# Weight-product prologue: high-part matmuls issued ahead of the low parts, with the first weight split shared between two engines

A Trainium2 kernel in raw Bass, reviewed for correctness before it was run.

## The reference

~~~python
import numpy as np
import jax
import jax.numpy as jnp
def _softmax(x, axis=-1):
    return jax.nn.softmax(x, axis=axis)
def _gelu(x):
    return jax.nn.gelu(x, approximate=True)
def _silu(x):
    return jax.nn.silu(x)
def _sigmoid(x):
    return jax.nn.sigmoid(x)
def _layernorm(x, axis=-1, eps=1e-5):
    m = jnp.mean(x, axis=axis, keepdims=True)
    v = jnp.var(x, axis=axis, keepdims=True)
    return (x - m) / jnp.sqrt(v + eps)
def _scatter_add(tgt, idx, src, axis=0):
    return tgt.at[idx].add(src)
def _segment_sum(src, seg, n):
    return jax.ops.segment_sum(src, seg, n)
kernel_name = 'mk_adj_seq_d1_adj_512_ac7c18'
def setup_inputs(seed: int = 0):
    np.random.seed(seed)
    _w = jnp.asarray
    def _rec_inputs():
        import jax
        import jax.numpy as jnp
        _gk = jax.random.key(seed)
        x = 7.22e-05 + 1 * jax.random.normal(jax.random.fold_in(_gk, 1), (32, 512, 512), jnp.float32)
        _w = (1.0 + jnp.arange(512, dtype=jnp.float32)) ** -0.5
        _w = _w / _w.mean()
        _pij = jnp.clip(0.0078125 * _w[:, None] * _w[None, :], 0.0, 1.0)
        _a = jax.random.uniform(jax.random.fold_in(_gk, 2), (32, 512, 512)) < _pij
        adj = _a.astype(jnp.int32)
        return x, adj
    x, adj = _rec_inputs()
    def _L0_gnn_setup():
        import jax, jax.numpy as jnp
        import numpy as np
        import math
        D = 512
        B, L = (8, 2048)
        EPS = 1e-05
        def layer_norm(y, gamma, beta):
            mu = jnp.mean(y, axis=-1, keepdims=True)
            var = jnp.mean(jnp.square(y - mu), axis=-1, keepdims=True)
            return (y - mu) * jax.lax.rsqrt(var + EPS) * gamma + beta
        key = jax.random.key(seed)
        ks = jax.random.split(key, 8)
        s = 1.0 / math.sqrt(D)
        x = jax.random.normal(ks[0], (B, L, D), dtype=jnp.float32)
        adj = jax.random.randint(ks[1], (B, L, L), 0, 2, dtype=jnp.int32)
        Wq = jax.random.normal(ks[2], (D, D), dtype=jnp.float32) * s
        Wk = jax.random.normal(ks[3], (D, D), dtype=jnp.float32) * s
        Wv = jax.random.normal(ks[4], (D, D), dtype=jnp.float32) * s
        Wo = jax.random.normal(ks[5], (D, D), dtype=jnp.float32) * s
        bo = jnp.zeros((D,), dtype=jnp.float32)
        gamma = jnp.ones((D,), dtype=jnp.float32)
        beta = jnp.zeros((D,), dtype=jnp.float32)
        return {'x': x, 'adj': adj, 'Wq': Wq, 'Wk': Wk, 'Wv': Wv, 'Wo': Wo, 'bo': bo, 'gamma': gamma, 'beta': beta}
    _L0_gnn_all = _L0_gnn_setup()
    _L0_gnn_in = {k: v for k, v in _L0_gnn_all.items() if k in ('Wq', 'Wk', 'Wv', 'Wo', 'bo', 'gamma', 'beta', )}
    del _L0_gnn_all
    return {
        "x": x,
        "adj": adj,
        "L0_gnn_Wq": _L0_gnn_in["Wq"],
        "L0_gnn_Wk": _L0_gnn_in["Wk"],
        "L0_gnn_Wv": _L0_gnn_in["Wv"],
        "L0_gnn_Wo": _L0_gnn_in["Wo"],
        "L0_gnn_bo": _L0_gnn_in["bo"],
        "L0_gnn_gamma": _L0_gnn_in["gamma"],
        "L0_gnn_beta": _L0_gnn_in["beta"],
    }
def reference(x, adj, L0_gnn_Wq, L0_gnn_Wk, L0_gnn_Wv, L0_gnn_Wo, L0_gnn_bo, L0_gnn_gamma, L0_gnn_beta):
    import jax
    import jax.numpy as jnp
    def _L0_gnn_ref(x, adj, Wq, Wk, Wv, Wo, bo, gamma, beta):
        import jax, jax.numpy as jnp
        import numpy as np
        import math
        D = 512
        B, L = (8, 2048)
        EPS = 1e-05
        def layer_norm(y, gamma, beta):
            mu = jnp.mean(y, axis=-1, keepdims=True)
            var = jnp.mean(jnp.square(y - mu), axis=-1, keepdims=True)
            return (y - mu) * jax.lax.rsqrt(var + EPS) * gamma + beta
        d_out = Wq.shape[1]
        scale = 1.0 / math.sqrt(d_out)
        Q = x @ Wq
        K = x @ Wk
        V = x @ Wv
        sc = jnp.einsum('bld,bmd->blm', Q, K) * scale
        mask = adj == 0
        sc = jnp.where(mask, -jnp.inf, sc)
        all_inf = jnp.all(mask, axis=-1, keepdims=True)
        sc = jnp.where(all_inf, 0.0, sc)
        w = jax.nn.softmax(sc, axis=-1)
        out = jnp.einsum('blm,bmd->bld', w, V)
        y = x + out @ Wo + bo
        return layer_norm(y, gamma, beta)
    x = _L0_gnn_ref(x, adj, L0_gnn_Wq, L0_gnn_Wk, L0_gnn_Wv, L0_gnn_Wo, L0_gnn_bo, L0_gnn_gamma, L0_gnn_beta)
    return x
_drawn_inputs = setup_inputs
def setup_inputs(seed=0):
    import zlib
    import numpy as np
    out = dict(_drawn_inputs(seed))
    spreads = {'L0_gnn_bo': (0.0, 0.1), 'L0_gnn_gamma': (1.0, 0.2), 'L0_gnn_beta': (0.0, 0.1)}
    factors = {}
    for name, (base, spread) in spreads.items():
        noise = np.random.default_rng([zlib.crc32(name.encode()), seed]).standard_normal(out[name].shape)
        drawn = base * np.exp(spread * noise) if base else spread * noise
        out[name] = jnp.asarray(drawn.astype(out[name].dtype))
    for name, factor in factors.items():
        out[name] = (out[name] * factor).astype(out[name].dtype)
    return out
~~~

## The kernel before

This version passed the check below.

~~~python
from contextlib import ExitStack
import concourse.bass as bass
from concourse import mybir
F32 = mybir.dt.float32
F32R = mybir.dt.float32r
I32 = mybir.dt.int32
ALU = mybir.AluOpType
ACT = mybir.ActivationFunctionType
P = 128
EPS = 1e-5
MASKED = -(2.0 ** 126)
def graph_attention(nc, xT, x, adj, wqT, wkT, wvT, wo, bo, gamma, beta, out):
    B, L, D = x.shape
    C = D // P
    R = L // P
    assert L == D and C == R and B % 2 == 0
    SCALE = float(D) ** -0.5
    STEPS = R
    x_rows = x.rearrange("b (i p) d -> b p i d", p=P)
    adj_rows = adj.rearrange("b (i p) m -> b p i m", p=P)
    out_rows = out.rearrange("b (i p) d -> b p i d", p=P)
    with ExitStack() as ctx:
        def sb(name, shape, dt=F32):
            return ctx.enter_context(nc.sbuf_tensor(name, shape, dt))
        def sem(name):
            return ctx.enter_context(nc.semaphore(name))
        def split_pair(name):
            return sb(name + "_hi", [P, C, D], F32R), sb(name + "_lo", [P, C, D], F32R)
        m_qk = split_pair("m_qk")
        m_vo = split_pair("m_vo")
        x_t = [split_pair(f"x_t{k}") for k in range(2)]
        q_t = split_pair("q_t")
        v = [split_pair(f"v{k}") for k in range(2)]
        p_t = split_pair("p_t")
        x_t_raw = sb("x_t_raw", [P, C, L])
        adj_raw = sb("adj_raw", [P, R, L], I32)
        mask_add = sb("mask_add", [P, R, L])
        probs = sb("probs", [P, R, L])
        resid = [sb(f"resid{k}", [P, R, D]) for k in range(2)]
        y = [sb(f"y{k}", [P, R, D]) for k in range(2)]
        gamma_bc = sb("gamma_bc", [P, D])
        beta_bc = sb("beta_bc", [P, D])
        bo_bc = sb("bo_bc", [P, D])
        ident = sb("ident", [P, P])
        neg_max = sb("neg_max", [P, 2, R])
        row_sum = sb("row_sum", [P, 2, R])
        row_inv = sb("row_inv", [P, 2, R])
        stats = sb("stats", [P, 2, R, 6])
        mean_var = sb("mean_var", [P, 2, R, 2])
        var_eps = sb("var_eps", [P, 2, R])
        rstd = sb("rstd", [P, 2, R])
        neg_mean_rstd = sb("neg_mean_rstd", [P, 2, R])
        neg_mean = sb("neg_mean", [P, 2, R])
        minus_half = sb("minus_half", [P, R])
        minus_one = sb("minus_one", [P, R])
        eps = sb("eps", [P, R])
        wait_slot = sb("wait_slot", [P, 2, R, 2])
        banks = [ctx.enter_context(nc.psum_tensor(f"bank{k}", [P, 512], F32)) for k in range(8)]
        w_loaded = [sem(f"w_loaded{k}") for k in range(2 * C)]
        ln_loaded = sem("ln_loaded")
        xt_loaded = sem("xt_loaded")
        adj_loaded = sem("adj_loaded")
        x_loaded = sem("x_loaded")
        w_hi = sem("w_hi")
        w_lo = sem("w_lo")
        m_ps = sem("m_ps")
        m_hi = sem("m_hi")
        m_lo = sem("m_lo")
        xt_hi = sem("xt_hi")
        xt_lo = sem("xt_lo")
        q_ps = sem("q_ps")
        q_hi = sem("q_hi")
        q_lo = sem("q_lo")
        v_ps = sem("v_ps")
        v_hi = sem("v_hi")
        v_lo = sem("v_lo")
        s_ps = sem("s_ps")
        mask_ready = sem("mask_ready")
        masked = sem("masked")
        exp_done = sem("exp_done")
        pt_ps = sem("pt_ps")
        pt_hi = sem("pt_hi")
        pt_lo = sem("pt_lo")
        o_ps = sem("o_ps")
        inv_ready = sem("inv_ready")
        resid_ready = sem("resid_ready")
        y_ready = sem("y_ready")
        stats_ready = sem("stats_ready")
        moments_ready = sem("moments_ready")
        rstd_step = sem("rstd_step")
        last_var = sem("last_var")
        last_rstd = sem("last_rstd")
        last_scaled = sem("last_scaled")
        last_z = sem("last_z")
        last_out = sem("last_out")
        last_chunk_out = sem("last_chunk_out")
        last_stored = sem("last_stored")
        z_ready = sem("z_ready")
        scaled = sem("scaled")
        out_ready = sem("out_ready")
        stored = sem("stored")
        ident_zero = sem("ident_zero")
        ident_ready = sem("ident_ready")
        const_ready = sem("const_ready")
        w_raw = [resid[0], resid[1], y[0], y[1]]
        w_src = [wqT, wkT, wvT, wo]
        w_part = [v[0], v[1], p_t, q_t]
        early, late = range(C - 2), range(C - 2, C)
        def half_of(group):
            return banks[4 * (group % 2):4 * (group % 2) + 4]
        block = ctx.enter_context(nc.Block())
        @block.sync
        def _(sp):
            def load_xt(b):
                sp.dma_start(x_t_raw[:], xT[b]).then_inc(xt_loaded, 16)
            def load_adj(b):
                sp.dma_start(adj_raw[:], adj_rows[b]).then_inc(adj_loaded, 16)
            def load_x(b, par):
                sp.dma_start(resid[par][:], x_rows[b]).then_inc(x_loaded, 16)
            def store(b, par, first=False):
                if not first:
                    sp.wait_ge(stored, 16 * b)
                sp.wait_ge(out_ready, STEPS * b + STEPS)
                sp.dma_start(out_rows[b], y[par][:]).then_inc(stored, 16)
            def graph(b, par, ahead=2, behind=True, second=False):
                if ahead >= 1:
                    sp.wait_ge(mask_ready, b + 1)
                    load_adj(b + 1)
                    sp.wait_ge(resid_ready, STEPS * b + STEPS)
                    if behind:
                        sp.wait_ge(y_ready, STEPS * b)
                    load_x(b + 1, 1 - par)
                if ahead >= 2:
                    sp.wait_ge(xt_lo, STEPS * b + 2 * STEPS)
                    load_xt(b + 2)
                if behind:
                    store(b - 1, 1 - par, first=second)
            for k in range(2 * C):
                for w in (2 * (k // C), 2 * (k // C) + 1):
                    c = k % C
                    sp.dma_start(w_raw[w][:, c, :], w_src[w][P * c:P * c + P, :]).then_inc(w_loaded[k], 16)
            load_xt(0)
            for row, tile in ((gamma, gamma_bc), (beta, beta_bc), (bo, bo_bc)):
                sp.dma_start(tile[:], row.rearrange("(a d) -> a d", a=1).broadcast_to([P, D])).then_inc(ln_loaded, 16)
            load_adj(0)
            sp.wait_ge(xt_lo, STEPS)
            load_xt(1)
            sp.wait_ge(w_lo, 4 * C)
            load_x(0, 0)
            graph(0, 0, behind=False)
            graph(1, 1, second=True)
            with sp.Fori(2, B - 4, 2) as b:
                graph(b, 0)
                graph(b + 1, 1)
            graph(B - 4, 0)
            graph(B - 3, 1)
            graph(B - 2, 0, ahead=1)
            graph(B - 1, 1, ahead=0)
            for i in range(R):
                if i < R - 1:
                    sp.wait_ge(last_out, i + 1)
                else:
                    sp.wait_ge(last_chunk_out, 1)
                sp.dma_start(out_rows[B - 1][:, i, :], y[1][:, i, :]).then_inc(last_stored, 16)
            sp.wait_ge(stored, 16 * (B - 1))
            sp.wait_ge(last_stored, 16 * R)
        @block.tensor
        def _(pe):
            def product(bank, a, a_cols, b, signal):
                (a_hi, a_lo), (b_hi, b_lo) = a, b
                for c in range(C):
                    pe.matmul(bank[:], a_hi[:, c, a_cols], b_hi[:, c, :], start=(c == 0), stop=False)
                    pe.matmul(bank[:], a_hi[:, c, a_cols], b_lo[:, c, :], start=False, stop=False)
                    last = pe.matmul(bank[:], a_lo[:, c, a_cols], b_hi[:, c, :], start=False, stop=(c == C - 1))
                last.then_inc(signal, 1)
            def cols(k):
                return slice(P * k, P * k + P)
            def scores(b, par, half, first=False, last=False):
                pe.wait_ge(q_lo, STEPS * b + STEPS)
                if last:
                    pe.wait_ge(pt_lo, STEPS * b)
                elif not first:
                    pe.wait_ge(v_lo, STEPS * b + STEPS)
                for i in range(R):
                    product(half_of(half)[i], q_t, cols(i), x_t[par], s_ps)
            def queries(b, par, first=False, chunks=range(C)):
                pe.wait_ge(xt_lo, STEPS * b + STEPS)
                if first:
                    pe.wait_ge(v_lo, STEPS)
                else:
                    pe.wait_ge(y_ready, STEPS * b - STEPS)
                for e in chunks:
                    product(half_of(par)[e], m_qk, cols(e), x_t[par], q_ps)
            def transposes(b, half, last=False):
                if not last:
                    pe.wait_ge(exp_done, STEPS * b + STEPS)
                for i in range(R):
                    if last:
                        pe.wait_ge(exp_done, STEPS * b + i + 1)
                    for j in range(R):
                        done = pe.transpose(half_of(half)[i][:, cols(j)], probs[:, i, cols(j)], ident[:])
                    done.then_inc(pt_ps, 1)
            def values(b, par, half, free=None, chunks=range(R)):
                if free is not None:
                    pe.wait_ge(*free)
                for m in chunks:
                    if free is None and m % 2 == 0:
                        pe.wait_ge(q_lo, STEPS * b + m + 2)
                    product(half_of(half)[m], x_t[par], cols(m), m_vo, v_ps)
            def attend(b, par, half, freed=None):
                p_hi, p_lo = p_t
                v_hi_part, v_lo_part = v[par]
                if freed is None:
                    pe.wait_ge(pt_lo, STEPS * b + STEPS)
                for i in range(R):
                    if freed is not None:
                        pe.wait_ge(pt_lo, STEPS * b + i + 1)
                        pe.wait_ge(freed, STEPS * (B - 1) + i + 1)
                    bank = half_of(half)[i]
                    for j in range(R):
                        if freed is v_lo and i == 0:
                            pe.wait_ge(v_lo, STEPS * b + j + 1)
                        pe.matmul(bank[:], p_hi[:, i, cols(j)], v_hi_part[:, j, :], start=(j == 0), stop=False)
                        pe.matmul(bank[:], p_hi[:, i, cols(j)], v_lo_part[:, j, :], start=False, stop=False)
                        done = pe.matmul(bank[:], p_lo[:, i, cols(j)], v_hi_part[:, j, :], start=False, stop=(j == R - 1))
                    done.then_inc(o_ps, 1)
            for k in range(2):
                (a_hi, a_lo), (b_hi, b_lo) = w_part[2 * k], w_part[2 * k + 1]
                for c in range(C):
                    pe.wait_ge(w_lo, 2 * (C * k + c + 1))
                    for d in range(C):
                        bank = half_of(k)[d]
                        pe.matmul(bank[:], a_hi[:, c, cols(d)], b_hi[:, c, :], start=(c == 0), stop=False)
                        pe.matmul(bank[:], a_hi[:, c, cols(d)], b_lo[:, c, :], start=False, stop=False)
                        done = pe.matmul(bank[:], a_lo[:, c, cols(d)], b_hi[:, c, :], start=False, stop=(c == C - 1))
                        if c == C - 1:
                            done.then_inc(m_ps, 1)
            pe.wait_ge(m_lo, C)
            pe.wait_ge(xt_lo, STEPS)
            for e in range(C):
                product(half_of(0)[e], m_qk, cols(e), x_t[0], q_ps)
            values(0, 0, 1, free=(m_lo, 2 * C))
            pe.wait_ge(ident_ready, 1)
            def graph(b, par, first=False):
                scores(b, par, par, first=first)
                queries(b + 1, 1 - par, first=first)
                transposes(b, par)
                values(b + 1, 1 - par, 1 - par)
                attend(b, par, par)
            graph(0, 0, first=True)
            with pe.Fori(1, B - 3, 2) as b:
                graph(b, 1)
                graph(b + 1, 0)
            graph(B - 3, 1)
            scores(B - 2, 0, 0)
            queries(B - 1, 1, chunks=early)
            transposes(B - 2, 0)
            queries(B - 1, 1, chunks=late)
            attend(B - 2, 0, 1, freed=q_lo)
            scores(B - 1, 1, 0, last=True)
            values(B - 1, 1, 1, free=(y_ready, STEPS * (B - 1)), chunks=early)
            transposes(B - 1, 0, last=True)
            values(B - 1, 1, 1, free=(y_ready, STEPS * (B - 1)), chunks=late)
            attend(B - 1, 1, 1, freed=v_lo)
        @block.scalar
        def _(act):
            def high(dst, src, signal):
                act.activation(dst, src, ACT.Copy).then_inc(signal, 1)
            def split_xt(b, par):
                act.wait_ge(xt_loaded, 16 * b + 16)
                for c in range(C):
                    high(x_t[par][0][:, c, :], x_t_raw[:, c, :], xt_hi)
            def exponentials(b, par, half, first=False):
                if not first:
                    act.wait_ge(pt_ps, STEPS * b)
                for i in range(R):
                    act.wait_ge(masked, STEPS * b + i + 1)
                    act.activation(probs[:, i, :], half_of(half)[i][:], ACT.Exp, bias=neg_max[:, par, i:i + 1],
                                   scale=-1.0, accum_out=row_sum[:, par, i:i + 1]).then_inc(exp_done, 1)
            def normalise(b, par):
                act.wait_ge(rstd_step, 4 * b + 4)
                for i in range(R):
                    act.activation(y[par][:, i, :], y[par][:, i, :], ACT.Identity,
                                   bias=neg_mean_rstd[:, par, i:i + 1], scale=rstd[:, par, i:i + 1]).then_inc(z_ready, 1)
            def high_q(b, par, chunks=range(C)):
                for e in chunks:
                    act.wait_ge(q_ps, STEPS * b + e + 1)
                    high(q_t[0][:, e, :], half_of(par)[e][:], q_hi)
            def high_v(b, par, half, chunks=range(R)):
                for m in chunks:
                    act.wait_ge(v_ps, STEPS * b + m + 1)
                    high(v[par][0][:, m, :], half_of(half)[m][:], v_hi)
            def high_pt(b, half):
                for i in range(R):
                    act.wait_ge(pt_ps, STEPS * b + i + 1)
                    high(p_t[0][:, i, :], half_of(half)[i][:], pt_hi)
            for k in range(2 * C):
                act.wait_ge(w_loaded[k], 32)
                for w in (2 * (k // C), 2 * (k // C) + 1):
                    high(w_part[w][0][:, k % C, :], w_raw[w][:, k % C, :], w_hi)
            for d in range(C):
                act.wait_ge(m_ps, d + 1)
                high(m_qk[0][:, d, :], half_of(0)[d][:], m_hi)
            split_xt(0, 0)
            for d in range(C):
                act.wait_ge(m_ps, C + d + 1)
                high(m_vo[0][:, d, :], half_of(1)[d][:], m_hi)
            high_q(0, 0)
            high_v(0, 0, 1)
            split_xt(1, 1)
            def graph(b, par, ahead=2, behind=True):
                exponentials(b, par, par, first=not behind)
                if behind:
                    normalise(b - 1, 1 - par)
                if ahead < 2:
                    high_q(b + 1, 1 - par, early)
                    high_pt(b, par)
                    high_q(b + 1, 1 - par, late)
                    return
                high_q(b + 1, 1 - par)
                act.wait_ge(s_ps, STEPS * b + STEPS)
                split_xt(b + 2, par)
                high_pt(b, par)
                high_v(b + 1, 1 - par, 1 - par)
            graph(0, 0, behind=False)
            with act.Fori(1, B - 3, 2) as b:
                graph(b, 1)
                graph(b + 1, 0)
            graph(B - 3, 1)
            graph(B - 2, 0, ahead=1)
            exponentials(B - 1, 1, 0)
            normalise(B - 2, 0)
            high_v(B - 1, 1, 1, early)
            high_pt(B - 1, 0)
            high_v(B - 1, 1, 1, late)
            for i in range(R - 1):
                act.wait_ge(last_rstd, i + 1)
                act.wait_ge(last_scaled, i + 1)
                act.activation(y[1][:, i, :], y[1][:, i, :], ACT.Copy, scale=rstd[:, 1, i:i + 1]).then_inc(last_z, 1)
        @block.vector
        def _(dve):
            def low(dst, src, high_part, signal):
                dve.tensor_tensor(dst, src, high_part.bitcast(F32), ALU.subtract).then_inc(signal, 1)
            def split_xt(b, par):
                for c in range(C):
                    dve.wait_ge(xt_hi, STEPS * b + c + 1)
                    low(x_t[par][1][:, c, :], x_t_raw[:, c, :], x_t[par][0][:, c, :], xt_lo)
            def additive_mask(b):
                dve.wait_ge(adj_loaded, 16 * b + 16)
                dve.tensor_scalar(mask_add[:], adj_raw[:], 0.0, MASKED, ALU.is_equal, ALU.mult).then_inc(mask_ready, 1)
            def hold_wait(par, i, use):
                dve.memset(wait_slot[:, par, i, use:use + 1], 0.0)
            def mask_scores(b, par, i, half):
                if i == 0:
                    dve.wait_ge(mask_ready, b + 1)
                dve.wait_ge(s_ps, STEPS * b + i + 1)
                hold_wait(par, i, 0)
                bank = half_of(half)[i]
                dve.tensor_tensor_reduce(bank[:], bank[:], mask_add[:, i, :], -SCALE, 3.0e38, ALU.add, ALU.min,
                                         neg_max[:, par, i:i + 1]).then_inc(masked, 1)
            def moments(b, par, i):
                dve.wait_ge(y_ready, STEPS * b + i + 1)
                dve.bn_stats(stats[:, par, i, :], y[par][:, i, :]).then_inc(stats_ready, 1)
                dve.wait_ge(stats_ready, STEPS * b + i + 1)
                hold_wait(par, i, 1)
                dve.bn_aggr(mean_var[:, par, i, :], stats[:, par, i, :]).then_inc(moments_ready, 1)
            def low_q(b, par, chunks=range(C)):
                for e in chunks:
                    dve.wait_ge(q_hi, STEPS * b + e + 1)
                    low(q_t[1][:, e, :], half_of(par)[e][:], q_t[0][:, e, :], q_lo)
            def low_v(b, par, half, chunks=range(R)):
                for m in chunks:
                    dve.wait_ge(v_hi, STEPS * b + m + 1)
                    low(v[par][1][:, m, :], half_of(half)[m][:], v[par][0][:, m, :], v_lo)
            def low_pt(b, half):
                for i in range(R):
                    dve.wait_ge(pt_hi, STEPS * b + i + 1)
                    low(p_t[1][:, i, :], half_of(half)[i][:], p_t[0][:, i, :], pt_lo)
            def inverse_sums(b, par, reuse=True):
                dve.wait_ge(exp_done, STEPS * b + STEPS)
                dve.reciprocal(row_inv[:, par, :], row_sum[:, par, :]).then_inc(inv_ready, 1)
                dve.wait_ge(inv_ready, b + 1)
                dve.wait_ge(resid_ready, STEPS * b + STEPS)
                if reuse:
                    dve.wait_ge(stored, 16 * b - 16)
            def output(b, par, i, half):
                dve.wait_ge(o_ps, STEPS * b + i + 1)
                dve.scalar_tensor_tensor(y[par][:, i, :], half_of(half)[i][:], row_inv[:, par, i:i + 1],
                                         resid[par][:, i, :], ALU.mult, ALU.add).then_inc(y_ready, 1)
            for k in range(2 * C):
                for w in (2 * (k // C), 2 * (k // C) + 1):
                    dve.wait_ge(w_hi, 2 * k + w % 2 + 1)
                    low(w_part[w][1][:, k % C, :], w_raw[w][:, k % C, :], w_part[w][0][:, k % C, :], w_lo)
            for d in range(C):
                dve.wait_ge(m_hi, d + 1)
                low(m_qk[1][:, d, :], half_of(0)[d][:], m_qk[0][:, d, :], m_lo)
            split_xt(0, 0)
            for d in range(C):
                dve.wait_ge(m_hi, C + d + 1)
                low(m_vo[1][:, d, :], half_of(1)[d][:], m_vo[0][:, d, :], m_lo)
            additive_mask(0)
            low_q(0, 0)
            low_v(0, 0, 1)
            split_xt(1, 1)
            def graph(b, par, ahead=2, behind=True, reuse=True):
                for i in range(R):
                    mask_scores(b, par, i, par)
                    if behind:
                        moments(b - 1, 1 - par, i)
                if ahead >= 2:
                    low_q(b + 1, 1 - par)
                    additive_mask(b + 1)
                    split_xt(b + 2, par)
                    low_pt(b, par)
                    low_v(b + 1, 1 - par, 1 - par)
                else:
                    low_q(b + 1, 1 - par, early)
                    low_pt(b, par)
                    low_q(b + 1, 1 - par, late)
                    additive_mask(b + 1)
                inverse_sums(b, par, reuse)
                for i in range(R):
                    output(b, par, i, par if ahead >= 2 else 1 - par)
            graph(0, 0, behind=False, reuse=False)
            graph(1, 1, reuse=False)
            with dve.Fori(2, B - 2, 2) as b:
                graph(b, 0)
                graph(b + 1, 1)
            graph(B - 2, 0, ahead=1)
            for i in range(R):
                mask_scores(B - 1, 1, i, 0)
                moments(B - 2, 0, i)
            low_v(B - 1, 1, 1, early)
            low_pt(B - 1, 0)
            low_v(B - 1, 1, 1, late)
            inverse_sums(B - 1, 1)
            for i in range(R):
                chunk = y[1][:, i, :]
                output(B - 1, 1, i, 1)
                moments(B - 1, 1, i)
                dve.wait_ge(moments_ready, STEPS * (B - 1) + i + 1)
                dve.scalar_tensor_tensor(chunk, chunk, mean_var[:, 1, i, 0:1], gamma_bc[:],
                                         ALU.subtract, ALU.mult).then_inc(last_scaled, 1)
            dve.wait_ge(last_rstd, R)
            dve.wait_ge(last_scaled, R)
            dve.scalar_tensor_tensor(chunk, chunk, rstd[:, 1, R - 1:R], beta_bc[:],
                                     ALU.mult, ALU.add).then_inc(last_chunk_out, 1)
        @block.gpsimd
        def _(pool):
            pool.memset(minus_half[:], -0.5).then_inc(const_ready, 1)
            pool.memset(minus_one[:], -1.0).then_inc(const_ready, 1)
            pool.memset(eps[:], EPS).then_inc(const_ready, 1)
            pool.memset(ident[:], 0.0).then_inc(ident_zero, 1)
            pool.wait_ge(ident_zero, 1)
            pool.affine_select(out=ident[:], in_=ident[:], compare_op=ALU.not_equal, fill=1.0, base=0,
                               pattern=[[-1, P]], channel_multiplier=1).then_inc(ident_ready, 1)
            pool.wait_ge(const_ready, 3)
            pool.wait_ge(ln_loaded, 48)
            def residual(b, par):
                pool.wait_ge(x_loaded, 16 * b + 16)
                for i in range(R):
                    pool.tensor_tensor(resid[par][:, i, :], resid[par][:, i, :], bo_bc[:], ALU.add).then_inc(resid_ready, 1)
            def deviation(b, par):
                pool.wait_ge(moments_ready, STEPS * b + STEPS)
                pool.tensor_tensor(var_eps[:, par, :], mean_var[:, par, :, 1], eps[:], ALU.add).then_inc(rstd_step, 1)
                pool.wait_ge(rstd_step, 4 * b + 1)
                pool.tensor_tensor(rstd[:, par, :], var_eps[:, par, :], minus_half[:], ALU.pow).then_inc(rstd_step, 1)
                pool.tensor_tensor(neg_mean[:, par, :], mean_var[:, par, :, 0], minus_one[:], ALU.mult).then_inc(rstd_step, 1)
                pool.wait_ge(rstd_step, 4 * b + 3)
                pool.tensor_tensor(neg_mean_rstd[:, par, :], neg_mean[:, par, :], rstd[:, par, :], ALU.mult).then_inc(rstd_step, 1)
            def affine(b, par):
                for i in range(R):
                    pool.wait_ge(z_ready, STEPS * b + i + 1)
                    pool.tensor_tensor(y[par][:, i, :], y[par][:, i, :], gamma_bc[:], ALU.mult).then_inc(scaled, 1)
                for i in range(R):
                    pool.wait_ge(scaled, STEPS * b + i + 1)
                    pool.tensor_tensor(y[par][:, i, :], y[par][:, i, :], beta_bc[:], ALU.add).then_inc(out_ready, 1)
            residual(0, 0)
            with pool.Fori(0, B - 2, 2) as b:
                residual(b + 1, 1)
                deviation(b, 0)
                affine(b, 0)
                residual(b + 2, 0)
                deviation(b + 1, 1)
                affine(b + 1, 1)
            residual(B - 1, 1)
            deviation(B - 2, 0)
            affine(B - 2, 0)
            def last_deviation(i):
                pool.wait_ge(moments_ready, STEPS * (B - 1) + i + 1)
                pool.tensor_tensor(var_eps[:, 1, i:i + 1], mean_var[:, 1, i, 1:2], eps[:, 0:1], ALU.add).then_inc(last_var, 1)
                pool.wait_ge(last_var, i + 1)
                pool.tensor_tensor(rstd[:, 1, i:i + 1], var_eps[:, 1, i:i + 1], minus_half[:, 0:1], ALU.pow).then_inc(last_rstd, 1)
            def last_shift(i):
                pool.wait_ge(last_z, i + 1)
                pool.tensor_tensor(y[1][:, i, :], y[1][:, i, :], beta_bc[:], ALU.add).then_inc(last_out, 1)
            for i in range(R - 1):
                last_deviation(i)
                if i >= 1:
                    last_shift(i - 1)
            last_deviation(R - 1)
            last_shift(R - 2)
def kernel(x, adj, L0_gnn_Wq, L0_gnn_Wk, L0_gnn_Wv, L0_gnn_Wo, L0_gnn_bo, L0_gnn_gamma, L0_gnn_beta):
    import numpy as np
    import concourse.bacc as bacc
    from concourse.bass_utils import run_bass_kernel_spmd
    x = np.asarray(x)
    B, L, D = x.shape
    arrays = {
        "xT": np.ascontiguousarray(x.transpose(0, 2, 1).reshape(B, D // P, P, L).transpose(0, 2, 1, 3)),
        "x": np.ascontiguousarray(x),
        "adj": np.ascontiguousarray(np.asarray(adj)),
        "wqT": np.ascontiguousarray(np.asarray(L0_gnn_Wq).T),
        "wkT": np.ascontiguousarray(np.asarray(L0_gnn_Wk).T),
        "wvT": np.ascontiguousarray(np.asarray(L0_gnn_Wv).T),
        "wo": np.ascontiguousarray(np.asarray(L0_gnn_Wo)),
        "bo": np.ascontiguousarray(np.asarray(L0_gnn_bo)),
        "gamma": np.ascontiguousarray(np.asarray(L0_gnn_gamma)),
        "beta": np.ascontiguousarray(np.asarray(L0_gnn_beta)),
    }
    nc = bacc.Bacc("TRN2", target_bir_lowering=False, num_devices=1)
    args = [nc.dram_tensor(f"in_{n}", a.shape, mybir.dt.from_np(a.dtype), kind="ExternalInput").ap() for n, a in arrays.items()]
    out = nc.dram_tensor("out_y", x.shape, F32, kind="ExternalOutput").ap()
    graph_attention(nc, *args, out)
    r = run_bass_kernel_spmd(nc, [{f"in_{n}": a for n, a in arrays.items()}], core_ids=[0])
    return r.results[0]["out_y"]
~~~

## The change

The prologue forms the two folded weight products from hi/lo float32r splits of the four weight matrices. This version lets the tensor engine start each chunk's hi-by-hi matmuls as soon as the high parts exist, and it waits for the low parts only before the two cross terms. To shorten the first step, the vector engine produces the first high chunk of the second weight itself while the scalar engine produces that of the first. A new semaphore, `w_hi_first`, carries that one result, and the `w_hi` thresholds are renumbered to match.

~~~diff
--- before.py
+++ after.py
@@ -61,8 +61,9 @@
         xt_loaded = sem("xt_loaded")
         adj_loaded = sem("adj_loaded")
         x_loaded = sem("x_loaded")
         w_hi = sem("w_hi")
+        w_hi_first = sem("w_hi_first")
         w_lo = sem("w_lo")
         m_ps = sem("m_ps")
         m_hi = sem("m_hi")
         m_lo = sem("m_lo")
@@ -226,14 +227,17 @@
                     done.then_inc(o_ps, 1)
             for k in range(2):
                 (a_hi, a_lo), (b_hi, b_lo) = w_part[2 * k], w_part[2 * k + 1]
                 for c in range(C):
+                    pe.wait_ge(w_hi, 2 * (C * k + c) + 1)
+                    if k == 0 and c == 0:
+                        pe.wait_ge(w_hi_first, 1)
+                    for d in range(C):
+                        pe.matmul(half_of(k)[d][:], a_hi[:, c, cols(d)], b_hi[:, c, :], start=(c == 0), stop=False)
                     pe.wait_ge(w_lo, 2 * (C * k + c + 1))
                     for d in range(C):
-                        bank = half_of(k)[d]
-                        pe.matmul(bank[:], a_hi[:, c, cols(d)], b_hi[:, c, :], start=(c == 0), stop=False)
-                        pe.matmul(bank[:], a_hi[:, c, cols(d)], b_lo[:, c, :], start=False, stop=False)
-                        done = pe.matmul(bank[:], a_lo[:, c, cols(d)], b_hi[:, c, :], start=False, stop=(c == C - 1))
+                        pe.matmul(half_of(k)[d][:], a_hi[:, c, cols(d)], b_lo[:, c, :], start=False, stop=False)
+                        done = pe.matmul(half_of(k)[d][:], a_lo[:, c, cols(d)], b_hi[:, c, :], start=False, stop=(c == C - 1))
                         if c == C - 1:
                             done.then_inc(m_ps, 1)
             pe.wait_ge(m_lo, C)
             pe.wait_ge(xt_lo, STEPS)
@@ -296,9 +300,10 @@
                     high(p_t[0][:, i, :], half_of(half)[i][:], pt_hi)
             for k in range(2 * C):
                 act.wait_ge(w_loaded[k], 32)
                 for w in (2 * (k // C), 2 * (k // C) + 1):
-                    high(w_part[w][0][:, k % C, :], w_raw[w][:, k % C, :], w_hi)
+                    if (k, w) != (0, 1):
+                        high(w_part[w][0][:, k % C, :], w_raw[w][:, k % C, :], w_hi)
             for d in range(C):
                 act.wait_ge(m_ps, d + 1)
                 high(m_qk[0][:, d, :], half_of(0)[d][:], m_hi)
             split_xt(0, 0)
@@ -386,11 +391,16 @@
             def output(b, par, i, half):
                 dve.wait_ge(o_ps, STEPS * b + i + 1)
                 dve.scalar_tensor_tensor(y[par][:, i, :], half_of(half)[i][:], row_inv[:, par, i:i + 1],
                                          resid[par][:, i, :], ALU.mult, ALU.add).then_inc(y_ready, 1)
+            dve.wait_ge(w_loaded[0], 32)
+            dve.tensor_copy(w_part[1][0][:, 0, :], w_raw[1][:, 0, :]).then_inc(w_hi_first, 1)
             for k in range(2 * C):
                 for w in (2 * (k // C), 2 * (k // C) + 1):
-                    dve.wait_ge(w_hi, 2 * k + w % 2 + 1)
+                    if (k, w) == (0, 1):
+                        dve.wait_ge(w_hi_first, 1)
+                    else:
+                        dve.wait_ge(w_hi, 2 * k + w % 2 + (k == 0))
                     low(w_part[w][1][:, k % C, :], w_raw[w][:, k % C, :], w_part[w][0][:, k % C, :], w_lo)
             for d in range(C):
                 dve.wait_ge(m_hi, d + 1)
                 low(m_qk[1][:, d, :], half_of(0)[d][:], m_qk[0][:, d, :], m_lo)
~~~

## The check

The check is the build for the chip, then a run in the instruction-level simulator with its race detector on. The run must end, and the outputs must be finite and agree with the reference within bounds. The ways it can end:

A. it passes
B. a data race: two accesses to the same memory (SBUF, PSUM or DRAM) that nothing orders, a PSUM bank conflict among them
C. a semaphore race: a wait that different increments can meet, or an increment or clear that is not ordered with a wait and can change what the wait sees
D. deadlock or hang: instructions wait on each other for ever, whether the build finds the cycle, the simulator stops, or the run times out
E. NaN or inf turns up in an output or on the way
F. wrong values: finite, but they differ from the reference by more than the check allows
G. a read of memory that was never written or still holds another tile's data, or an access out of bounds
H. the build refuses the kernel: no space, an operand or instruction that the hardware rules do not allow, or a check of the builder such as low-precision accumulation
I. the chip stops the program with an error

## The review, before the run

**Renumbering of `w_hi` (highest risk).** C = 4, so the split loop runs k = 0..7 with two weights each. ScalarE now skips (0,1) and makes 15 increments.
- Its running values are (0,0)→1, (1,0)→2, (1,1)→3, (2,0)→4, and so on up to (7,3)→15. For k ≥ 1 the value is 2k + w%2.
- VectorE waits on `2 * k + w % 2 + (k == 0)`. This gives 1 for (0,0), 2 for (1,0), 3 for (1,1) and 15 for (7,3), all exact. (0,1) waits on `w_hi_first` instead.
- TensorE waits on `2 * (C * k + c) + 1`. Chunk 0 needs 1 plus `w_hi_first`, chunk 1 needs 3, chunk 4 needs 9 and chunk 7 needs 15. From chunk 1 on, each threshold is the second high part of its chunk, and the last equals the total, so no wait is one short or unreachable.
- `w_hi` has one incrementing engine, as do `w_hi_first` and `w_lo`, so no two engines' increments can meet one wait.

**`w_lo`.** VectorE still runs all 16 `low` calls. TensorE's `2 * (C * k + c + 1)` and SP's `sp.wait_ge(w_lo, 4 * C)` still hold.

**The moved high part.** The `tensor_copy` reads `w_raw[1][:, 0, :]` after `dve.wait_ge(w_loaded[0], 32)`. Two DMAs add 16 each, so 32 means both have fully landed.
- It writes `w_part[1][0][:, 0, :]`, which is the hi tile of `v[1]`.
- The same-engine read in `low` for (0,1) waits on `w_hi_first`, so it does not rely on VectorE program order.
- TensorE's read as `b_hi[:, 0, :]` waits on the same semaphore.
- ScalarE writes other chunks of that tile, so the byte ranges are disjoint.

**Reuse of those buffers.** `resid[1]` is refilled by `load_x` long after `w_lo` reaches 16, and that count covers the copy through `low` (0,1). `v[1]` hi is overwritten by ScalarE only after `v_ps`. TensorE raises `v_ps` after its `w_hi_first` wait and after every weight matmul. `p_t` and `q_t` are likewise rewritten only after later TensorE signals.

**PSUM.** For each k, four accumulation groups are open in four different banks, as before.
- Within each bank the order is unchanged: hi·hi, hi·lo, lo·hi per chunk. `start` is only on c = 0's hi·hi and `stop` only on c = 3's lo·hi.
- One bank holds only one open group, so no `start` clears another group's written bits.
- The k = 1 matmuls use banks 4–7 while ScalarE and VectorE evacuate banks 0–3.
- `m_ps` is raised after the last matmul of each bank. The other matmuls need no signal, because TensorE matmuls complete in program order (the Trainium skill, "TensorE: Matmul & The Clock Gate").

**Deadlock.** VectorE's first copy waits only on a DMA. ScalarE's high parts wait only on DMAs. TensorE waits on both. No weight-phase wait on ScalarE or VectorE depends on TensorE until `m_ps`.

**Dtypes and numerics.** The copy is fp32 into a float32r tile. VectorE already writes float32r tiles in `low`, so the output type is in use on that engine. A rounding different from ScalarE's would be absorbed, because `low` subtracts the high part actually stored. Even an unrounded copy would cost only reduced precision on one 128-row chunk of one weight.

**Build.** One more semaphore makes 54 named ones, below the 256 on the core, of which some are reserved. Two waits ahead of one matmul already occur elsewhere (`m_lo` then `xt_lo`). All operands start at partition 0, so quadrants match. `bank` is no longer assigned in the weight loop and nothing there reads it.

**Later phases.** No line of the per-graph loops or the tail changes, and neither `w_hi` nor `w_hi_first` is used there.

The place that deserves least trust is the special first chunk. The offset `(k == 0)` and the skipped increment must agree across three engines, and the table above shows that they do. The remaining doubt is the float32r `tensor_copy`.

Chances: A 93%, B 2%, C 1%, D 1%, E 0.5%, F 1%, G 0.5%, H 0.8%, I 0.2%.

Forecast: A.

## The result

The version passed the check.

## Which parts matter

Each of these was run through the same check:

- the change without its part at lines 230 to 235 (from `pe.wait_ge(w_lo, 2 * (C * k + c + 1))`) of the kernel before: passed the check
- the change without its part at lines 390 to 392 (from `for k in range(2 * C):`) of the kernel before: read memory that it had not written, or went out of bounds ("RuntimeError: Attempt to read data for sbuf tensor v1_hi (id: 18) accessed memory that's uninitialized")

## Why

The change removes one ScalarE increment of `w_hi` and moves that piece of work to VectorE, so three engines must agree on new counts. They do.

**The moved write.** `if (k, w) != (0, 1):` stops ScalarE from writing `w_part[1][0][:, 0, :]`, chunk 0 of `v1_hi`. VectorE writes it instead, after `dve.wait_ge(w_loaded[0], 32)`, which is the full count of two DMAs. The readers are VectorE's own `low` for (0,1), held by `dve.wait_ge(w_hi_first, 1)`, and TensorE's hi·hi and lo·hi matmuls for k = 0, c = 0, all issued after `pe.wait_ge(w_hi_first, 1)`.

A run decides that the VectorE part is needed. Without it, the check stops with "Attempt to read data for sbuf tensor v1_hi (id: 18) accessed memory that's uninitialized". The counts show the path:
- The old wait for (0,1) was `2 * k + w % 2 + 1`, which is 2.
- With ScalarE's skip kept, `w_hi` reaches 2 when (1,0) is finished, so the wait passes on another piece's increment.
- `low` then reads a chunk that nothing wrote.
- TensorE cannot be the reader in that run, since its `w_hi_first` wait has no incrementer left.

**The renumbered waits.** ScalarE now makes 15 increments, and for k ≥ 1 piece (k, w) brings the value to 2k + w % 2. VectorE's `2 * k + w % 2 + (k == 0)` asks for exactly that, and for 1 at (0,0).
- Without `(k == 0)` the first wait would ask for 0 and hold nothing.
- With the old `+ 1` everywhere, the last wait would ask for 16 of 15 and hang.

Both slips are worked out from the counts and were not run.

**TensorE's early start.** `pe.wait_ge(w_hi, 2 * (C * k + c) + 1)` asks for 1, 3, … 15: from chunk 1 on, the chunk's second high part. For chunk 0 the 1 is its first high part; its second is not counted in `w_hi`, hence the extra `w_hi_first` wait. In the old order, `w_lo` covered both high parts, because each `low` follows its high part. The new hi·hi matmuls come before the `w_lo` wait, so they need waits of their own. A version with the early matmuls but without the `w_hi_first` wait was not run.

The run without the TensorE part passed. So the early start is not needed for correctness, and the split of work between ScalarE and VectorE holds with the old matmul order too.

**PSUM.** Each of the four groups per k has its own bank, so the interleaving over d mixes no two groups in one bank. Within a bank, `start` stays on the first matmul and `stop` on the last, and `m_ps` follows the last matmul of each bank.

**Reuse.** SP refills `resid` after `sp.wait_ge(w_lo, 4 * C)`. VectorE still makes all 16 `w_lo` increments, and the (0,1) one follows the new copy.

**What stays open.** No run left out the ScalarE part alone or any single wait. No timing is shown, so the gain is unknown. The pass shows that the fp32 copy into a float32r tile builds and keeps the output within bounds. It does not show that the copy rounds exactly as ScalarE's does.

## On a chip

The pass leaves open whether VectorE's `tensor_copy` into a float32r tile gives the same high part on a chip as in the simulator; nothing shown settles that. The effect is confined to chunk 0 of one weight. There `low` subtracts the stored high part, which makes up for a different rounding but not for a copy that does not round. No chip run and no timing is shown.

## The review in hindsight

The review was right, and the table of `w_hi` values decided it: 15 increments, value 2k + w % 2 for k ≥ 1, set against VectorE's and TensorE's thresholds. The run without the VectorE part bears out its choice of place, since it named the special first chunk as the one deserving least trust.

It also closed the same-engine read by pointing to the `w_hi_first` wait before `low` for (0,1), rather than leaning on VectorE's program order.

It could have said what leaving out VectorE's part, copy included, would do: the old threshold of 2 would be met by (1,0)'s increment, so the failure would be an unwritten read before any hang. That is an omission, not an error. Its doubt about the float32r copy was fair, and the pass settles it only as far as the check's bounds go.

## What to carry to other kernels

When one increment of a counting semaphore moves to another engine, write out the value after every remaining increment and recompute every wait on that semaphore. A stale threshold need not hang: in the run without the VectorE part the old wait of 2 was met by a different piece's increment, and since the copy was missing too, the run stopped on an unwritten read. When a consumer moves ahead of a wait, check what that wait covered indirectly and give the early reads waits of their own. Where one VectorE instruction reads what an earlier one wrote, look for a wait between them, because the Trainium skill's "VectorE: DVE Perf Modes" says the pipeline drain does not make that read safe.
